# Rework of the attention tail, the key/query stack semaphores, and the final residual add and output store

A Trainium2 kernel in raw Bass, reviewed for correctness before it was run.

## The reference

~~~python
import numpy as np
import jax
import jax.numpy as jnp
def _softmax(x, axis=-1):
    return jax.nn.softmax(x, axis=axis)
def _gelu(x):
    return jax.nn.gelu(x, approximate=True)
def _silu(x):
    return jax.nn.silu(x)
def _sigmoid(x):
    return jax.nn.sigmoid(x)
def _layernorm(x, axis=-1, eps=1e-05):
    m = jnp.mean(x, axis=axis, keepdims=True)
    v = jnp.var(x, axis=axis, keepdims=True)
    return (x - m) / jnp.sqrt(v + eps)
def _scatter_add(tgt, idx, src, axis=0):
    return tgt.at[idx].add(src)
def _segment_sum(src, seg, n):
    return jax.ops.segment_sum(src, seg, n)
kernel_name = 'mk_conv_attn_hybrid_d2_conv_nchw128_r4_a0959e'
def setup_inputs(seed: int=0):
    np.random.seed(seed)
    _w = jnp.asarray
    def _rec_inputs():
        import jax
        import jax.numpy as jnp
        _gk = jax.random.key(seed)
        x = -0.0002422 + 1 * jax.random.normal(jax.random.fold_in(_gk, 1), (32, 32, 16, 25), jnp.float32)
        return x
    x = _rec_inputs()
    def _L0_conv_setup():
        import jax, jax.numpy as jnp
        import numpy as np
        B, CIN, COUT, T, V = (32, 32, 32, 16, 25)
        CB = COUT // 4
        K = 5
        EPS = 1e-05
        def _bn(x, p):
            g, b, m, v = (p[0], p[1], p[2], p[3])
            s = g / jnp.sqrt(v + EPS)
            return x * s[None, :, None, None] + (b - m * s)[None, :, None, None]
        def _c1x1(x, W):
            return jnp.einsum('oc,bctv->botv', W, x)
        def _tconv(x, W, d):
            return jax.lax.conv_general_dilated(x, W[:, :, :, None], window_strides=(1, 1), padding=((2 * d, 2 * d), (0, 0)), rhs_dilation=(d, 1), dimension_numbers=('NCHW', 'OIHW', 'NCHW'))
        key = jax.random.key(seed)
        ks = iter(jax.random.split(key, 40))
        def adj(k):
            r = jax.random.uniform(k, (V, V))
            a = jnp.minimum(((r < 0.12) | (r.T < 0.12)).astype(jnp.float32) + jnp.eye(V, dtype=jnp.float32), 1.0)
            return a / jnp.maximum(a.sum(axis=1, keepdims=True), 1e-06)
        def bnp(k, c):
            k1, k2, k3, k4 = jax.random.split(k, 4)
            return jnp.stack([1.0 + 0.1 * jax.random.normal(k1, (c,)), 0.1 * jax.random.normal(k2, (c,)), 0.1 * jax.random.normal(k3, (c,)), jax.random.uniform(k4, (c,), minval=0.5, maxval=1.5)])
        def w(k, shape, fan_in):
            return jax.random.normal(k, shape) * (1.0 / np.sqrt(fan_in))
        inp = {'x': jax.random.normal(next(ks), (B, CIN, T, V), dtype=jnp.float32), 'A_learned': jax.random.normal(next(ks), (V, V), dtype=jnp.float32), 'A_flat': adj(next(ks)), 'A_intra': adj(next(ks)), 'A_inter': adj(next(ks)), 'Wgc': w(next(ks), (COUT, CIN), CIN), 'bn_gc': bnp(next(ks), COUT), 'Wb1': w(next(ks), (CB, COUT), COUT), 'bn_b1': bnp(next(ks), CB), 'Wt1': w(next(ks), (CB, CB, K), CB * K), 'bn_t1': bnp(next(ks), CB), 'Wb2': w(next(ks), (CB, COUT), COUT), 'bn_b2': bnp(next(ks), CB), 'Wt2': w(next(ks), (CB, CB, K), CB * K), 'bn_t2': bnp(next(ks), CB), 'Wb3': w(next(ks), (CB, COUT), COUT), 'bn_b3': bnp(next(ks), CB), 'bn_p3': bnp(next(ks), CB), 'Wb4': w(next(ks), (CB, COUT), COUT), 'bn_b4': bnp(next(ks), CB)}
        return inp
    _L0_conv_all = _L0_conv_setup()
    _L0_conv_in = {k: v for k, v in _L0_conv_all.items() if k in ('A_learned', 'A_flat', 'A_intra', 'A_inter', 'Wgc', 'bn_gc', 'Wb1', 'bn_b1', 'Wt1', 'bn_t1', 'Wb2', 'bn_b2', 'Wt2', 'bn_t2', 'Wb3', 'bn_b3', 'bn_p3', 'Wb4', 'bn_b4')}
    del _L0_conv_all
    def _L1_attn_setup():
        import jax, jax.numpy as jnp
        import numpy as np
        EMBED_DIM = 32
        GAMMA = 1.0
        B, S = (4, 1024)
        key = jax.random.key(seed)
        ks = jax.random.split(key, 6)
        return {'inputs': jax.random.normal(ks[0], (B, S, EMBED_DIM), dtype=jnp.float32), 'rotation_params': jax.random.normal(ks[1], (EMBED_DIM * EMBED_DIM,), dtype=jnp.float32), 'entangle_params': jax.random.normal(ks[2], (EMBED_DIM * EMBED_DIM,), dtype=jnp.float32), 'Wq': jax.random.normal(ks[3], (EMBED_DIM, EMBED_DIM), dtype=jnp.float32) / np.sqrt(EMBED_DIM), 'Wk': jax.random.normal(ks[4], (EMBED_DIM, EMBED_DIM), dtype=jnp.float32) / np.sqrt(EMBED_DIM), 'Wv': jax.random.normal(ks[5], (EMBED_DIM, EMBED_DIM), dtype=jnp.float32) / np.sqrt(EMBED_DIM)}
    _L1_attn_all = _L1_attn_setup()
    _L1_attn_in = {k: v for k, v in _L1_attn_all.items() if k in ('rotation_params', 'entangle_params', 'Wq', 'Wk', 'Wv')}
    del _L1_attn_all
    def _L1_ffn_setup():
        import jax, jax.numpy as jnp
        import numpy as np
        BN_EPS = 1e-05
        key = jax.random.key(seed)
        k1, k2, k3 = jax.random.split(key, 3)
        B, T, I, H = (16, 512, 32, 32)
        x = jax.random.normal(k1, (B, T, I), dtype=jnp.float32)
        W = jax.random.normal(k2, (H, I), dtype=jnp.float32) * (1.0 / np.sqrt(I))
        V = jnp.linalg.qr(jax.random.normal(k3, (H, H), dtype=jnp.float32))[0]
        gamma = jnp.ones((H,), dtype=jnp.float32)
        beta = jnp.zeros((H,), dtype=jnp.float32)
        return {'x': x, 'W': W, 'V': V, 'gamma': gamma, 'beta': beta}
    _L1_ffn_all = _L1_ffn_setup()
    _L1_ffn_in = {k: v for k, v in _L1_ffn_all.items() if k in ('W', 'V', 'gamma', 'beta')}
    del _L1_ffn_all
    return {'x': x, 'L0_conv_A_learned': _L0_conv_in['A_learned'], 'L0_conv_A_flat': _L0_conv_in['A_flat'], 'L0_conv_A_intra': _L0_conv_in['A_intra'], 'L0_conv_A_inter': _L0_conv_in['A_inter'], 'L0_conv_Wgc': _L0_conv_in['Wgc'], 'L0_conv_bn_gc': _L0_conv_in['bn_gc'], 'L0_conv_Wb1': _L0_conv_in['Wb1'], 'L0_conv_bn_b1': _L0_conv_in['bn_b1'], 'L0_conv_Wt1': _L0_conv_in['Wt1'], 'L0_conv_bn_t1': _L0_conv_in['bn_t1'], 'L0_conv_Wb2': _L0_conv_in['Wb2'], 'L0_conv_bn_b2': _L0_conv_in['bn_b2'], 'L0_conv_Wt2': _L0_conv_in['Wt2'], 'L0_conv_bn_t2': _L0_conv_in['bn_t2'], 'L0_conv_Wb3': _L0_conv_in['Wb3'], 'L0_conv_bn_b3': _L0_conv_in['bn_b3'], 'L0_conv_bn_p3': _L0_conv_in['bn_p3'], 'L0_conv_Wb4': _L0_conv_in['Wb4'], 'L0_conv_bn_b4': _L0_conv_in['bn_b4'], 'L1_attn_rotation_params': _L1_attn_in['rotation_params'], 'L1_attn_entangle_params': _L1_attn_in['entangle_params'], 'L1_attn_Wq': _L1_attn_in['Wq'], 'L1_attn_Wk': _L1_attn_in['Wk'], 'L1_attn_Wv': _L1_attn_in['Wv'], 'L1_ffn_W': _L1_ffn_in['W'], 'L1_ffn_V': _L1_ffn_in['V'], 'L1_ffn_gamma': _L1_ffn_in['gamma'], 'L1_ffn_beta': _L1_ffn_in['beta']}
def reference(x, L0_conv_A_learned, L0_conv_A_flat, L0_conv_A_intra, L0_conv_A_inter, L0_conv_Wgc, L0_conv_bn_gc, L0_conv_Wb1, L0_conv_bn_b1, L0_conv_Wt1, L0_conv_bn_t1, L0_conv_Wb2, L0_conv_bn_b2, L0_conv_Wt2, L0_conv_bn_t2, L0_conv_Wb3, L0_conv_bn_b3, L0_conv_bn_p3, L0_conv_Wb4, L0_conv_bn_b4, L1_attn_rotation_params, L1_attn_entangle_params, L1_attn_Wq, L1_attn_Wk, L1_attn_Wv, L1_ffn_W, L1_ffn_V, L1_ffn_gamma, L1_ffn_beta):
    import jax
    import jax.numpy as jnp
    def _L0_conv_ref(x, A_learned, A_flat, A_intra, A_inter, Wgc, bn_gc, Wb1, bn_b1, Wt1, bn_t1, Wb2, bn_b2, Wt2, bn_t2, Wb3, bn_b3, bn_p3, Wb4, bn_b4):
        import jax, jax.numpy as jnp
        import numpy as np
        B, CIN, COUT, T, V = (32, 32, 32, 16, 25)
        CB = COUT // 4
        K = 5
        EPS = 1e-05
        def _bn(x, p):
            g, b, m, v = (p[0], p[1], p[2], p[3])
            s = g / jnp.sqrt(v + EPS)
            return x * s[None, :, None, None] + (b - m * s)[None, :, None, None]
        def _c1x1(x, W):
            return jnp.einsum('oc,bctv->botv', W, x)
        def _tconv(x, W, d):
            return jax.lax.conv_general_dilated(x, W[:, :, :, None], window_strides=(1, 1), padding=((2 * d, 2 * d), (0, 0)), rhs_dilation=(d, 1), dimension_numbers=('NCHW', 'OIHW', 'NCHW'))
        res = x
        h = CIN // 2
        x = jnp.concatenate([x[:, :h], jnp.einsum('bctv,vw->bctw', x[:, h:], A_flat)], axis=1)
        x = jnp.concatenate([jnp.einsum('bctv,vw->bctw', x[:, :h], A_intra), jnp.einsum('bctv,vw->bctw', x[:, h:], A_inter)], axis=1)
        Al = jnp.abs(A_learned)
        d = jnp.maximum(Al.sum(axis=1), 1e-06) ** (-0.5)
        An = d[:, None] * Al * d[None, :]
        x_agg = jnp.einsum('bctv,vw->bctw', x, An)
        y = jax.nn.relu(_bn(_c1x1(x + x_agg, Wgc), bn_gc))
        b1 = _bn(_tconv(jax.nn.relu(_bn(_c1x1(y, Wb1), bn_b1)), Wt1, 1), bn_t1)
        b2 = _bn(_tconv(jax.nn.relu(_bn(_c1x1(y, Wb2), bn_b2)), Wt2, 2), bn_t2)
        p = jax.nn.relu(_bn(_c1x1(y, Wb3), bn_b3))
        p = jax.lax.reduce_window(p, -jnp.inf, jax.lax.max, (1, 1, 3, 1), (1, 1, 1, 1), ((0, 0), (0, 0), (1, 1), (0, 0)))
        b3 = _bn(p, bn_p3)
        b4 = _bn(_c1x1(y, Wb4), bn_b4)
        out = jnp.concatenate([b1, b2, b3, b4], axis=1)
        return jax.nn.relu(out + res)
    def _L1_attn_ref(inputs, rotation_params, entangle_params, Wq, Wk, Wv):
        import jax, jax.numpy as jnp
        import numpy as np
        EMBED_DIM = 32
        GAMMA = 1.0
        B, S = (4, 1024)
        D = EMBED_DIM
        rot = rotation_params.reshape(D, -1)
        ent = entangle_params.reshape(D, -1)
        rotated = jnp.einsum('bsd,de->bse', inputs, rot)
        entangled = jnp.einsum('bsd,de->bse', inputs, ent)
        Q = jnp.einsum('bsd,ed->bse', rotated, Wq)
        K = jnp.einsum('bsd,ed->bse', entangled, Wk)
        V = jnp.einsum('bsd,ed->bse', inputs, Wv)
        q2 = jnp.sum(Q * Q, axis=-1)
        k2 = jnp.sum(K * K, axis=-1)
        qk = jnp.einsum('bqd,bkd->bqk', Q, K)
        dist2 = q2[:, :, None] + k2[:, None, :] - 2.0 * qk
        scores = jnp.exp(-GAMMA * dist2)
        attn = jax.nn.softmax(scores, axis=-1)
        return jnp.einsum('bqk,bkd->bqd', attn, V)
    def _L1_ffn_ref(x, W, V, gamma, beta):
        import jax, jax.numpy as jnp
        import numpy as np
        BN_EPS = 1e-05
        B, T, H = (x.shape[0], x.shape[1], W.shape[0])
        Wx = jnp.einsum('bti,hi->bth', x, W)
        flat = Wx.reshape(B * T, H)
        mean = jnp.mean(flat, axis=0)
        var = jnp.var(flat, axis=0)
        Wx = ((flat - mean) * jax.lax.rsqrt(var + BN_EPS) * gamma + beta).reshape(B, T, H)
        Vt = V.T
        def step(yt, wx_t):
            yt = jax.nn.sigmoid(wx_t + yt @ Vt)
            return (yt, yt)
        y0 = jnp.zeros((B, H), dtype=Wx.dtype)
        _, ys = jax.lax.scan(step, y0, jnp.swapaxes(Wx, 0, 1))
        return jnp.swapaxes(ys, 0, 1)
    def _gn(v, G=32, eps=1e-05):
        B_, C_, H_, W_ = v.shape
        g = v.reshape(B_, G, C_ // G, H_, W_)
        m = jnp.mean(g, axis=(2, 3, 4), keepdims=True)
        s = jnp.var(g, axis=(2, 3, 4), keepdims=True)
        return ((g - m) / jnp.sqrt(s + eps)).reshape(v.shape)
    def _ln_c(v, eps=1e-06):
        m = jnp.mean(v, axis=1, keepdims=True)
        s = jnp.var(v, axis=1, keepdims=True)
        return (v - m) / jnp.sqrt(s + eps)
    def _ln_t(v, eps=1e-05):
        m = jnp.mean(v, axis=-1, keepdims=True)
        s = jnp.var(v, axis=-1, keepdims=True)
        return (v - m) / jnp.sqrt(s + eps)
    def _to_tokens(v):
        B_, C_, H_, W_ = v.shape
        return v.reshape(B_, C_, H_ * W_).transpose(0, 2, 1)
    def _from_tokens(t, like):
        B_, C_, H_, W_ = like.shape
        return t.transpose(0, 2, 1).reshape(B_, C_, H_, W_)
    x = _L0_conv_ref(x, L0_conv_A_learned, L0_conv_A_flat, L0_conv_A_intra, L0_conv_A_inter, L0_conv_Wgc, L0_conv_bn_gc, L0_conv_Wb1, L0_conv_bn_b1, L0_conv_Wt1, L0_conv_bn_t1, L0_conv_Wb2, L0_conv_bn_b2, L0_conv_Wt2, L0_conv_bn_t2, L0_conv_Wb3, L0_conv_bn_b3, L0_conv_bn_p3, L0_conv_Wb4, L0_conv_bn_b4)
    t = _to_tokens(x)
    t = t + _L1_attn_ref(_ln_t(t), L1_attn_rotation_params, L1_attn_entangle_params, L1_attn_Wq, L1_attn_Wk, L1_attn_Wv)
    t = t + _L1_ffn_ref(_ln_t(t), L1_ffn_W, L1_ffn_V, L1_ffn_gamma, L1_ffn_beta)
    x = _from_tokens(t, x)
    return x
_drawn_inputs = setup_inputs
def setup_inputs(seed=0):
    import zlib
    import numpy as np
    out = dict(_drawn_inputs(seed))
    spreads = {'L1_ffn_gamma': (1.0, 0.587), 'L1_ffn_beta': (0.0, 0.549)}
    factors = {}
    for name, (base, spread) in spreads.items():
        noise = np.random.default_rng([zlib.crc32(name.encode()), seed]).standard_normal(out[name].shape)
        drawn = base * np.exp(spread * noise) if base else spread * noise
        out[name] = jnp.asarray(drawn.astype(out[name].dtype))
    for name, factor in factors.items():
        out[name] = (out[name] * factor).astype(out[name].dtype)
    return out
~~~

## The kernel before

This version passed the check below.

Parts that the change does not touch are left out, as marked.

~~~python
from contextlib import ExitStack
import numpy as np
import concourse.bass as bass
from concourse import mybir
F32 = mybir.dt.float32
BF16 = mybir.dt.bfloat16
I32 = mybir.dt.int32
ALU = mybir.AluOpType
ACT = mybir.ActivationFunctionType
B, C, T, V = 32, 32, 16, 25
N = T * V
NB = 4
G = B // NB
PAIRS = G // 2
P = NB * C
BR, CB, K = 4, C // 4, 5
CH = C // 2
TT, MT = 4, 100
OUTER = (-2, -1, 1, 2)
PAD = 4 * V
BN_EPS = LN_EPS = 1e-5
L = 10
NC = N // L
UNROLL = 5
BANKS = (0, 1, 2, 3, 1)
COLS = G * NC
HALF = COLS // 2
PROB = NB * TT * N
RB = 8
TWO_ONES = float(np.frombuffer(np.uint32(0x3F803F80).tobytes(), np.float32)[0])
MEET = (2.0 ** -18) ** 2
COLUMNS = {}
def _place(at, *entries):
    for name, width in entries:
        COLUMNS[name] = (at, width)
        at += width
    return at
MIX_AT = _place(0, ("center", P), ("mean", P), ("wT", P), ("w", P), ("vT", P), ("avg4", P))
LATE_W = _place(MIX_AT, ("mix", P), ("branch", P), ("taps", 2 * P), ("middle", P), ("rotT", P), ("wqT", P),
                ("entT", P), ("wkT", P), ("wvT", P), ("sel", C))
KEEP_AT = _place(LATE_W, ("al", MT), ("alT", MT), ("intraT", MT), ("interT", MT), ("flatT", MT))
ALL_W = _place(KEEP_AT, ("ident", P), ("bn_g", 3), ("bn_b", 3), ("bn_m", 3), ("bn_v", 3), ("keep", 3), ("pass", 3),
               ("not_first", 1), ("third", 1), ("gamma", 1), ("beta", 1), ("eps", 1), ("ones", C))
assert KEEP_AT - MIX_AT >= NB * N
def build(nc, x_tok, x, consts, out):
    with ExitStack() as ctx:
        def sb(name, shape, dt=F32):
            return ctx.enter_context(nc.sbuf_tensor(name, shape, dt))
        def sem(name):
            return ctx.enter_context(nc.semaphore(name))
# ... lines 51 to 65 left out
        ps = ctx.enter_context(nc.psum_tensor("ps", [P, 8, 512], F32))
# ... lines 67 to 107 left out
        at_y = B * N // 2
        yb = stacks[:, at_y:at_y + (L + 1) * COLS].rearrange("p (s g c) -> p s g c", s=L + 1, g=G)
        at_y += (L + 1) * COLS
        ys, yd = (stacks[:, at_y + n * COLS:at_y + (n + 1) * COLS].rearrange("p (g c) -> p g c", g=G)
                  for n in range(2))
        at_y += 2 * COLS
        outs = stacks[:, at_y:at_y + G * N].rearrange("p (g n) -> p g n", n=N)
        dka, dqa, dkb, dqb = (nc.dram_tensor(name, [G, P, n * N], BF16, kind="Internal").ap()
                              for name, n in (("dka", 4), ("dqa", 4), ("dkb", 2), ("dqb", 2)))
        de = nc.dram_tensor("de", [PAIRS, P, N], BF16, kind="Internal").ap()
        def col(n, w=1, rows=P):
            return small[0:rows, n:n + w]
        rowsum, dmax, dln, dcol = (col(n, 1, MT) for n in range(4))
        bn_ln, bn_r, bn_s, bn_ms, bn_h = (col(4 + 3 * n, 3) for n in range(5))
        bn_s2, bn_h2 = col(19, 3), col(22, 3)
        mv, mm, tot, m2, vv, lnv, rsv, scl, msc, shf, okc = (
            col(25, 2), col(27, 2), col(29, 2), *(col(n) for n in range(31, 39)))
        S_GC, S_Z, S_POST = 0, 1, 2
        K_AT, Q_AT = (0, 1, 2), (1, 2, 0)
        early_in, late_in, x_tok_in, x_in, one_rows, stack_in, e_rows_in, e_stored, out_done = (
            sem(n) for n in ("early_in", "late_in", "x_tok_in", "x_in", "one_rows", "stack_in", "e_rows_in",
                             "e_stored", "out_done"))
        kq_stored = [sem("kq_stored0"), sem("kq_stored1")]
        zeroed, abs_done, dve_c, act_c, pe_c, prep_done = (
            sem(n) for n in ("zeroed", "abs_done", "dve_c", "act_c", "pe_c", "prep_done"))
        (v_mixed, y0_ready, mixed, y_ready, branched, zp_ready, mx_ready, u_ready, u_act, pooled, tapped, ts_ready,
         t0_ready) = (
            sem(n) for n in ("v_mixed", "y0_ready", "mixed", "y_ready", "branched", "zp_ready", "mx_ready",
                             "u_ready", "u_act", "pooled", "tapped", "ts_ready", "t0_ready"))
        (centered, sq_ready, var_done, ln_ready, rstd_ready, xl_ready, kq_done, k1_ready, q1_ready, rk_ready,
         rq_ready, seconds, parts_ready, v_done, v_ready, e_done, es_ready, e_step, e_ready) = (
            sem(n) for n in ("centered", "sq_ready", "var_done", "ln_ready", "rstd_ready", "xl_ready", "kq_done",
                             "k1_ready", "q1_ready", "rk_ready", "rq_ready", "seconds", "parts_ready", "v_done",
                             "v_ready", "e_done", "es_ready", "e_step", "e_ready"))
        (s_done, e1_done, p_ready, part_sum, psum_ready, sums_done, vb_ready, pv_done, rden_ready, nrm_ready,
         t1_ready) = (
            sem(n) for n in ("s_done", "e1_done", "p_ready", "part_sum", "psum_ready", "sums_done", "vb_ready",
                             "pv_done", "rden_ready", "nrm_ready", "t1_ready"))
        centered2, sq2_ready, var2_done, ln2_ready, rs2_ready, xl2_ready, wx_done, stat_ready = (
            sem(n) for n in ("centered2", "sq2_ready", "var2_done", "ln2_ready", "rs2_ready", "xl2_ready",
                             "wx_done", "stat_ready"))
        bn_c, bn_pe, bn_act, wsc_ready, start_ok, cmp_c, cmp_pe, flag_ok, y_final, add_a, add_b = (
            sem(n) for n in ("bn_c", "bn_pe", "bn_act", "wsc_ready", "start_ok", "cmp_c", "cmp_pe", "flag_ok",
                             "y_final", "add_a", "add_b"))
        pre = [sem("pre0"), sem("pre1")]
        y_ok = [sem("y_ok0"), sem("y_ok1")]
        CREDIT = 2
        CREDIT1 = 1
        CREDIT_DMA = 16
        ACT_TAPS = (2, 3)
        def tap_input(par, j, k):
            o = PAD + V * OUTER[k] * (j + 1)
            return tap_in[par][j][C * k:C * k + C, :], zp[par][C * j:C * j + C, o:o + N]
        def at(t, g):
            return t[:, bass.ds(g, 1), :].rearrange("p o n -> p (o n)")
        block = ctx.enter_context(nc.Block())
        @block.sync
        def _(sp):
            sp.dma_start(cst[:, LATE_W:], consts[:, LATE_W:]).then_inc(early_in, 16)
            def load_tokens(i):
                sp.dma_start(xks[0:MT], x_tok[2 * i:2 * i + 2].rearrange("g p n -> p g n")).then_inc(x_tok_in, 16)
            def block_in(dst, first, rows, src, g, done):
                sp.dma_start(dst[first:first + rows, bass.ds(NB * g, NB), :], src).then_inc(done, 16)
            def stack(i):
                later = not isinstance(i, int) or i > 0
                for par in range(2):
                    g = 2 * i + par
                    sp.wait_ge(parts_ready, 2 * g + 2)
                    kpp, qpp = kp[par], qp[par]
                    for scratch, lo, hi, part in (
                            (dka, 0, 2, kpp[:, 0:1].to_broadcast([P, 2, N])),
                            (dka, 2, 4, kpp[:, 1:2].to_broadcast([P, 2, N])),
                            (dqa, 0, 2, qpp[:, 1:3]), (dqa, 2, 4, qpp[:, 1:3]),
                            (dkb, 0, 2, kpp[:, 0:3:2]),
                            (dqb, 0, 2, qpp[:, 0:2])):
                        sp.dma_start(scratch[bass.ds(g, 1), :, N * lo:N * hi].rearrange("o p (s n) -> (o p) s n", n=N),
                                     part).then_inc(kq_stored[par], 16)
                sp.wait_ge(e_ready, i + 1 + CREDIT1)
                sp.dma_start(de[bass.ds(i, 1)].rearrange("o p n -> p (o n)"), ep[:, 2, :]).then_inc(e_stored, 16)
                for par in range(2):
                    g = 2 * i + par
                    if par or later:
                        sp.wait_ge(stack_in, 16 * 4 * g)
                    sp.wait_ge(kq_stored[par], 96 * i + 96 + CREDIT_DMA)
                    for dst, scratch, n in ((ka, dka, 4), (qa, dqa, 4), (kb, dkb, 2), (qb, dqb, 2)):
                        block_in(dst, 0, n * C, scratch[bass.ds(g, 1)].rearrange(
                            "o (b c) (s n) -> (c s) (o b) n", b=NB, n=N), g, stack_in)
                if later:
                    sp.wait_ge(e_rows_in, 16 * 4 * i)
                sp.wait_ge(e_stored, 16 * i + 16 + CREDIT_DMA)
                rows = de[bass.ds(i, 1)].rearrange("o (g h b r) n -> g h r (o b) n", g=2, h=2, b=NB)
                for par in range(2):
                    block_in(kb, 2 * C, 3, rows[par, 0, 0:3], 2 * i + par, e_rows_in)
                    block_in(qb, 2 * C + 3, 3, rows[par, 1, 0:3], 2 * i + par, e_rows_in)
            load_tokens(0)
            sp.dma_start(t0[:, :, :], x.rearrange("g p n -> p g n")).then_inc(x_in, 16)
            for s in (*kq_stored, e_stored):
                sp.sem_inc(s, CREDIT_DMA)
            sp.wait_ge(zeroed, 6)
            sp.dma_start(kb[67:70, :, :], qb[64:67, :, :]).then_inc(one_rows, 16)
            for i in range(PAIRS - 1):
                sp.wait_ge(v_mixed, 2 * i + 2)
                load_tokens(i + 1)
                if i >= 2:
                    stack(i - 2)
            with sp.Fori(PAIRS - 3, PAIRS) as i:
                stack(i)
            with sp.Fori(0, PAIRS) as i:
                for par, added in ((0, add_a), (1, add_b)):
                    g = 2 * i + par
                    sp.wait_ge(added, i + 1)
                    sp.dma_start(out[bass.ds(g, 1)].rearrange("o p n -> p (o n)"), at(outs, g)).then_inc(out_done, 16)
            sp.wait_ge(out_done, 16 * G)
        @block.gpsimd
        def _(pool):
            fills = [(zp[h][:, o:o + PAD], 0.0) for h in range(2) for o in (0, PAD + N)]
            fills += [(t[64:96, :, :].rearrange("p b n -> p (b n)").bitcast(F32), v) for t, v in ((kb, 0.0), (qb, TWO_ONES))]
            for n, (t, v) in enumerate(fills):
                if n:
                    pool.wait_ge(zeroed, n)
                nc.gpsimd.memset(t, v).then_inc(zeroed, 1)
            pool.wait_ge(zeroed, len(fills))
            pool.wait_ge(early_in, 16)
            with pool.Fori(0, PAIRS) as i:
                a, b, f = (ep[:, s, :] for s in range(3))
                pool.wait_ge(es_ready, 2 * i + 2 + CREDIT)
                pool.wait_ge(e_stored, 16 * i + CREDIT_DMA)
                nc.gpsimd.tensor_tensor(a, es, c_("not_first").to_broadcast([P, N]), ALU.mult).then_inc(e_step, 1)
                pool.wait_ge(e_step, 3 * i + 1)
                nc.gpsimd.tensor_tensor(es, es, a, ALU.add).then_inc(e_step, 1)
                pool.wait_ge(e_step, 3 * i + 2)
                nc.gpsimd.tensor_tensor(b, es, c_("third").to_broadcast([P, N]), ALU.mult).then_inc(e_step, 1)
                pool.wait_ge(e_step, 3 * i + 3)
                nc.gpsimd.tensor_tensor(f, es, b, ALU.add).then_inc(e_ready, 1)
            def values(g, par):
                nc.gpsimd.tensor_copy(vb[:, par, :], at(vst, g)).then_inc(vb_ready, 1)
            def residual(g):
                pool.wait_ge(nrm_ready, g + 1)
                nc.gpsimd.tensor_tensor(at(t0, g), at(t0, g), nrm, ALU.add).then_inc(t1_ready, 1)
            pool.wait_ge(v_ready, G + CREDIT)
            for par in range(2):
                values(par, par)
            with pool.Fori(0, PAIRS - 1) as i:
                for par in range(2):
                    residual(2 * i + par)
                    values(2 * i + 2 + par, par)
            for par in range(2):
                residual(G - 2 + par)
            pool.wait_ge(y_final, 1)
            with pool.Fori(0, PAIRS) as i:
                g = 2 * i + 1
                nc.gpsimd.tensor_tensor(
                    at(outs, g).rearrange("p (c s) -> p c s", s=L), at(t0, g).rearrange("p (c s) -> p c s", s=L),
                    yb[:, 1:L + 1, bass.ds(g, 1), :].rearrange("p s o c -> p c (o s)"), ALU.add).then_inc(add_b, 1)
        @block.scalar
        def _(act):
            act.dma_start(cst[:, 0:LATE_W], consts[:, 0:LATE_W]).then_inc(late_in, 16)
            nc.scalar.preload_act_table_set("natural_log_exp_and_others")
            act.wait_ge(early_in, 16)
            nc.scalar.activation(dd, c_("al", MT), ACT.Abs, accum_out=rowsum)
            nc.scalar.activation(t2, c_("alT", MT), ACT.Abs).then_inc(abs_done, 1)
            nc.scalar.activation(bn_ln, c_("bn_v"), ACT.Ln, bias=c_("eps")).then_inc(act_c, 1)
            act.wait_ge(act_c, 1)
            nc.scalar.activation(bn_r, bn_ln, ACT.Exp, scale=-0.5).then_inc(act_c, 1)
            act.wait_ge(dve_c, 1)
            nc.scalar.activation(dln, dmax, ACT.Ln).then_inc(act_c, 1)
            act.wait_ge(act_c, 3)
            nc.scalar.activation(dcol, dln, ACT.Exp, scale=-0.5).then_inc(act_c, 1)
            act.wait_ge(prep_done, 1)
            def y_relu(i):
                for par in range(2):
                    act.wait_ge(mixed, 2 * i + par + 1)
                    nc.scalar.activation(y4[par], ps[:, 2 * par + 1, 0:N], ACT.Relu, bias=bn_h2[:, S_GC:S_GC + 1],
                                         scale=bn_s2[:, S_GC:S_GC + 1]).then_inc(y_ready, 1)
            def branches(i):
                for par in range(2):
# ... lines 284 to 303 left out
            def inverse_roots(i):
# ... lines 305 to 308 left out
                for par in range(2):
                    act.wait_ge(ln_ready, 2 * i + par + 1)
                    nc.scalar.activation(rstd[par], rstd[par], ACT.Exp, scale=-0.5).then_inc(rstd_ready, 1)
            def kq_firsts(i):
                for par in range(2):
# ... lines 314 to 319 left out
            def v_and_squares(i):
                for par in range(2):
                    g = 2 * i + par
                    act.wait_ge(v_done, g + 1)
                    nc.scalar.copy(at(vst, g), ps[0:MT, 4 + 2 * par, :]).then_inc(v_ready, 1)
                    act.wait_ge(e_done, g + 1)
                    act.wait_ge(e_ready, i + 1)
# ... lines 327 to 330 left out
            t_relu(0)
            with act.Fori(0, PAIRS - 1) as i:
                squares(i)
                y_relu(i + 1)
# ... lines 335 to 339 left out
            def inner(g, par, u):
                act.wait_ge(s_done, 8 * g + u + 1)
                nc.scalar.activation(prob[par][:, u // 2, 2 * (u % 2):2 * (u % 2) + 2, :],
                                     ps[0:MT, 2 * (u % 2):2 * (u % 2) + 2, 0:N], ACT.Exp,
                                     scale=2.0).then_inc(e1_done, 1)
            def outer(g, par, u):
                act.wait_ge(e1_done, 8 * g + u + 1)
                p = prob[par][:, u // 2, 2 * (u % 2):2 * (u % 2) + 2, :]
                nc.scalar.activation(p, p, ACT.Exp).then_inc(p_ready, 1)
            def norm2(g, step):
                if step == 0:
                    act.wait_ge(centered2, g + 1)
                    nc.scalar.activation(sq2, ps[:, 6, 0:N], ACT.Square).then_inc(sq2_ready, 1)
                elif step == 1:
                    act.wait_ge(var2_done, g + 1)
                    nc.scalar.activation(rs2, ps[:, 7, 0:N], ACT.Ln, bias=c_("eps")).then_inc(ln2_ready, 1)
                else:
                    act.wait_ge(ln2_ready, g + 1)
                    nc.scalar.activation(rs2, rs2, ACT.Exp, scale=-0.5).then_inc(rs2_ready, 1)
            def weights(g, par):
                first = isinstance(g, int)
                if not first:
                    act.wait_ge(pv_done, g - 1)
                for u in range(8):
                    if first and g == 1 and u == 2:
                        for h in range(2):
                            act.wait_ge(kq_stored[h], 96 * PAIRS + CREDIT_DMA)
                    if first and g == 1 and u == 6:
                        act.wait_ge(e_stored, 16 * PAIRS + CREDIT_DMA)
                    inner(g, par, u)
                    if u:
                        outer(g, par, u - 1)
                    elif not first or g:
                        outer(g - 1, 1 - par, 7)
                    if not first and u in (1, 3, 4):
                        norm2(g - 2, (1, 3, 4).index(u))
            for step, first, end in ((squares, 0, 2), (inverse_roots, 2, 3), (kq_firsts, 3, 5), (v_and_squares, 5, 8)):
                step(PAIRS - 1)
                for u in range(first, end):
                    inner(0, 0, u)
                    if u:
                        outer(0, 0, u - 1)
            weights(1, 1)
            with act.Fori(1, PAIRS) as i:
                for par in range(2):
                    weights(2 * i + par, par)
            outer(G - 1, 1, 7)
            for g in (G - 2, G - 1):
                for step in range(3):
                    norm2(g, step)
            act.wait_ge(bn_c, 4)
            nc.scalar.activation(lnv, vv, ACT.Ln, bias=c_("eps")).then_inc(bn_act, 1)
            act.wait_ge(bn_act, 1)
            nc.scalar.activation(rsv, lnv, ACT.Exp, scale=-0.5).then_inc(bn_act, 1)
            nc.scalar.preload_act_table_set("sigmoid_and_others")
            act.wait_ge(wsc_ready, 1)
            act.wait_ge(bn_c, 8)
            def steps(base, count):
                with act.Fori(0, count // UNROLL) as i:
                    for k, bank in enumerate(BANKS):
                        s = UNROLL * i + k
                        for h in range(2):
                            act.wait_ge(pre[h], base + s + 1)
                            nc.scalar.activation(
                                yb[:, bass.ds(s + 1, 1), 4 * h:4 * h + 4, :].rearrange("p o g c -> p (o g c)"),
                                ps[:, 4 * h + bank, 0:HALF], ACT.Sigmoid, bias=shf).then_inc(y_ok[h], 1)
            for sweep in range(2):
                steps(L * sweep, L)
            act.wait_ge(flag_ok, 1)
            with act.If(act.value_load(flag[0:1, 0:1], min_val=0, max_val=1) != 0):
                with act.Fori(0, NC - 1) as k:
                    steps(2 * L + L * k, L)
        @block.vector
        def _(dve):
            count = [0]
            def link(ins, s=dve_c, c=count):
                c[0] += 1
                ins.then_inc(s, 1)
                dve.wait_ge(s, c[0])
            dve.wait_ge(early_in, 16)
            dve.wait_ge(abs_done, 1)
            link(nc.vector.tensor_scalar(dmax, rowsum, 1e-6, None, ALU.max))
# ... lines 422 to 459 left out
            def add_x(i):
                for par in range(2):
                    dve.wait_ge(tapped, 2 * i + par + 1)
                    nc.vector.scalar_tensor_tensor(out=ts[par], in0=ps[:, 2 * par + 1, 0:N],
                                                   scalar=bn_s2[:, S_POST:S_POST + 1], in1=at(t0, 2 * i + par),
                                                   op0=ALU.mult, op1=ALU.add).then_inc(ts_ready, 1)
            def norm(i):
                for par in range(2):
# ... lines 468 to 480 left out
            def parts(i):
                for par in range(2):
# ... lines 483 to 486 left out
                    for n, (r, p, slots) in enumerate(((rk, kp, K_AT), (rq, qp, Q_AT))):
                        dve.wait_ge(seconds, 2 * g + n + 1)
                        nc.vector.tensor_tensor(p[par][:, slots[2], :], r[par], p[par][:, slots[1], :],
                                                ALU.subtract).then_inc(parts_ready, 1)
            dve.wait_ge(x_in, 16)
            y_copy(0)
            tap_inputs(0)
# ... lines 494 to 504 left out
            def add_tiles(g, par, u):
# ... lines 506 to 509 left out
                if u % 2 == 0:
                    nc.vector.tensor_tensor(dst, p[:, 0, :], p[:, 1, :], ALU.add).then_inc(part_sum, 1)
                else:
                    for k in (2, 3):
                        dve.wait_ge(part_sum, n + k - 1)
                        nc.vector.tensor_tensor(dst, dst, p[:, k, :], ALU.add).then_inc(part_sum, 1)
            def reciprocals(g, first=False):
                dve.wait_ge(sums_done, g + 1)
                if first:
                    dve.wait_ge(e_stored, 16 * PAIRS + CREDIT_DMA)
                else:
                    dve.wait_ge(nrm_ready, g)
                nc.vector.reciprocal(rden, ps[:, 5, 0:N]).then_inc(rden_ready, 1)
            def quotient(g, first=False):
                dve.wait_ge(pv_done, g + 1)
                dve.wait_ge(rden_ready, g + 1)
                if not first:
                    dve.wait_ge(t1_ready, g)
                nc.vector.tensor_tensor(nrm, ps[:, 4, 0:N], rden, ALU.mult).then_inc(nrm_ready, 1)
            def norm2(g):
                dve.wait_ge(rs2_ready, g + 1)
                nc.vector.tensor_tensor(xs(g).rearrange("p (s c) -> p s c", s=L),
                                        ps[:, 6, 0:N].rearrange("p (c s) -> p s c", s=L),
                                        rs2.rearrange("p (c s) -> p s c", s=L), ALU.mult).then_inc(xl2_ready, 1)
            def stats(g):
                dve.wait_ge(wx_done, g + 1)
                nc.vector.bn_stats(at(stat, g), ps[:, 7, 0:N]).then_inc(stat_ready, 1)
            def attend(g, par, products, norms):
                if products:
                    dve.wait_ge(sums_done, g)
                for u in range(8):
                    if u == 7 and norms:
                        stats(g - 2)
                    add_tiles(g, par, u)
                    if products and u == 1:
                        reciprocals(g - 1, first=not norms)
                    if products and u == 4:
                        quotient(g - 1, first=not norms)
                    if norms and u == 3:
                        norm2(g - 2)
            dve.wait_ge(e_done, G)
            attend(0, 0, False, False)
            attend(1, 1, True, False)
            with dve.Fori(1, PAIRS) as i:
                for par in range(2):
                    attend(2 * i + par, par, True, True)
            norm2(G - 2)
            reciprocals(G - 1)
            quotient(G - 1)
            stats(G - 2)
            norm2(G - 1)
            stats(G - 1)
            bc = [0]
            def blink(ins):
                link(ins, bn_c, bc)
            dve.wait_ge(stat_ready, G + CREDIT1)
            blink(nc.vector.bn_aggr(mv, stat[:, :, :].rearrange("p g s -> p (g s)")))
            blink(nc.vector.tensor_tensor(m2, mv[:, 0:1], mv[:, 0:1], ALU.mult))
            nc.vector.tensor_copy(mm[:, 0:1], mv[:, 0:1])
            blink(nc.vector.tensor_tensor(mm[:, 1:2], mv[:, 1:2], m2, ALU.add))
            dve.wait_ge(bn_pe, 1)
            nc.vector.tensor_copy(tot, ps[:, 5, 0:2]).then_inc(cmp_c, 1)
            dve.wait_ge(cmp_c, 1)
            nc.vector.tensor_tensor(m2, tot[:, 0:1], tot[:, 0:1], ALU.mult).then_inc(cmp_c, 1)
            dve.wait_ge(cmp_c, 2)
            blink(nc.vector.tensor_tensor(vv, tot[:, 1:2], m2, ALU.subtract))
            dve.wait_ge(bn_act, 2)
            blink(nc.vector.tensor_tensor(scl, rsv, c_("gamma"), ALU.mult))
            blink(nc.vector.tensor_scalar(diag[:, :], c_("ident"), scl, None, ALU.mult))
            blink(nc.vector.tensor_tensor(msc, tot[:, 0:1], scl, ALU.mult))
            blink(nc.vector.tensor_tensor(shf, c_("beta"), msc, ALU.subtract))
            nc.vector.memset(yb[:, 0, :, :], 0.0).then_inc(start_ok, 1)
            dve.wait_ge(bn_pe, 2)
            nc.vector.tensor_copy(wsc[:, :], ps[:, 6, 0:P]).then_inc(wsc_ready, 1)
            def chain(base):
                for h in range(2):
                    dve.wait_ge(y_ok[h], base + CREDIT)
                nc.vector.tensor_copy(yb[:, 0, :, 1:NC], yb[:, L, :, 0:NC - 1]).then_inc(start_ok, 1)
            for h in range(2):
                dve.wait_ge(y_ok[h], L + CREDIT)
            nc.vector.tensor_copy(ys, yb[:, L, :, :]).then_inc(cmp_c, 1)
            chain(L)
            for h in range(2):
                dve.wait_ge(y_ok[h], 2 * L + CREDIT)
            dve.wait_ge(cmp_c, 3)
            nc.vector.tensor_tensor(yd, yb[:, L, :, :], ys, ALU.subtract).then_inc(cmp_c, 1)
            dve.wait_ge(cmp_c, 4)
            nc.vector.tensor_tensor(ys, yd, yd, ALU.mult).then_inc(cmp_c, 1)
            dve.wait_ge(cmp_c, 5)
            nc.vector.tensor_scalar(yd, ys, MEET, None, ALU.is_le, ALU.add, accum_out=okc).then_inc(cmp_c, 1)
            dve.wait_ge(cmp_pe, 1)
            nc.vector.tensor_scalar(flag[0:1, 0:1], ps[0:1, 7, 0:1], float(P * COLS), None,
                                    ALU.not_equal).then_inc(flag_ok, 1)
            dve.wait_ge(flag_ok, 1)
            with dve.If(dve.value_load(flag[0:1, 0:1], min_val=0, max_val=1) != 0):
                with dve.Fori(0, NC - 1) as k:
                    chain(2 * L + L * k)
                for h in range(2):
                    dve.wait_ge(y_ok[h], 2 * L + L * (NC - 1) + CREDIT)
            dve.sem_inc(y_final, 1)
            with dve.Fori(0, PAIRS) as i:
                g = 2 * i
                nc.vector.tensor_tensor(
                    at(outs, g).rearrange("p (c s) -> p c s", s=L), at(t0, g).rearrange("p (c s) -> p c s", s=L),
                    yb[:, 1:L + 1, bass.ds(g, 1), :].rearrange("p s o c -> p c (o s)"), ALU.add).then_inc(add_a, 1)
        @block.tensor
        def _(pe):
            mm_ = nc.tensor.matmul
            for s in (v_ready, es_ready, *y_ok):
                pe.sem_inc(s, CREDIT)
            for s in (e_ready, xl2_ready, stat_ready):
                pe.sem_inc(s, CREDIT1)
            pe.wait_ge(dve_c, 2)
            mm_(ps[0:MT, 2, 0:MT], t2, dd, start=True, stop=True).then_inc(pe_c, 1)
# ... lines 624 to 627 left out
            mm_(ps[0:MT, 0, 0:MT], c_("flatT", MT), t2, start=True, stop=True).then_inc(pe_c, 1)
            pe.wait_ge(late_in, 16)
            mm_(ps[:, 6, 0:P], c_("rotT"), c_("wqT"), start=True, stop=True).then_inc(pe_c, 1)
            mm_(ps[:, 7, 0:P], c_("entT"), c_("wkT"), start=True, stop=True).then_inc(pe_c, 1)
            pe.wait_ge(prep_done, 1)
            def mix_v(i):
                pe.wait_ge(x_tok_in, 16 * i + 16)
                for par in range(2):
                    if not isinstance(i, int):
# ... lines 637 to 654 left out
            def taps(i):
                for par in range(2):
# ... lines 657 to 664 left out
                    mm_(ps[:, 2 * par + 1, 0:N], c_("middle"), zp[par][:, PAD:PAD + N],
                        start=False, stop=True).then_inc(tapped, 1)
            def center(i):
                for par in range(2):
                    g = 2 * i + par
                    pe.wait_ge(t0_ready, g + 1)
                    pe.wait_ge(v_ready, g + 1)
                    mm_(ps[:, 4 + 2 * par, 0:N], c_("center"), at(t0, g), start=True, stop=True).then_inc(centered, 1)
            def variance(i):
                for par in range(2):
# ... lines 675 to 710 left out
            def scores(g, u):
# ... lines 712 to 720 left out
                last.then_inc(s_done, 1)
            def sums(g, first):
                pe.wait_ge(part_sum, 12 * g + 12)
                if not first:
                    pe.wait_ge(rden_ready, g)
                for b in range(NB):
                    last = mm_(ps[C * b:C * b + C, 5, 0:N], c_("ones", MT), psum[:, b, :], start=True, stop=True,
                               skip_group_check=True)
                last.then_inc(sums_done, 1)
            def products(g, par, k, first):
                if k in (0, 2):
                    pe.wait_ge(p_ready, 8 * g + 7 + k // 2)
                if k == 0:
                    pe.wait_ge(vb_ready, g + 1)
                    if not first:
                        pe.wait_ge(nrm_ready, g)
                for b in range(NB):
                    last = mm_(ps[C * b:C * b + C, 4, 0:N], vb[:, par, P * k + C * b:P * k + C * b + C],
# ... lines 739 to 741 left out
            def center2(g):
                pe.wait_ge(t1_ready, g + 1)
                pe.wait_ge(xl2_ready, g + 1)
                mm_(ps[:, 6, 0:N], c_("center"), at(t0, g), start=True, stop=True).then_inc(centered2, 1)
            def variance2(g):
                pe.wait_ge(sq2_ready, g + 1)
# ... lines 748 to 752 left out
            def attend(g, par, prods, norms):
                for u in range(8):
# ... lines 755 to 757 left out
                    if prods and 1 <= u < 5:
                        products(g - 1, 1 - par, u - 1, first=not norms)
                    if prods and u == 2:
                        sums(g - 1, first=not norms)
                    if norms and u == 2:
                        variance2(g - 2)
                    if norms and u == 7:
                        wx(g - 2)
            pe.wait_ge(one_rows, 16)
            pe.wait_ge(stack_in, 16 * 4)
            pe.wait_ge(e_rows_in, 16 * 4)
            for step, first, end in ((center, 0, 2), (variance, 2, 3), (project_kq, 3, 5), (project_v, 5, 8)):
                step(PAIRS - 1)
                for u in range(first, end):
                    scores(0, u)
            pe.wait_ge(v_ready, G + CREDIT)
            pe.wait_ge(es_ready, G + CREDIT)
            pe.wait_ge(stack_in, 16 * 4 * 2)
            attend(1, 1, True, False)
            with pe.Fori(1, PAIRS) as i:
                pe.wait_ge(e_rows_in, 16 * 4 * i + 16 * 4)
                for par in range(2):
                    g = 2 * i + par
                    pe.wait_ge(stack_in, 16 * 4 * (g + 1))
                    attend(g, par, True, True)
            center2(G - 2)
            for k in range(TT):
                products(G - 1, 1, k, False)
                if k == 1:
                    variance2(G - 2)
                if k == 2:
                    sums(G - 1, False)
            wx(G - 2)
            center2(G - 1)
            variance2(G - 1)
            wx(G - 1)
            pe.wait_ge(bn_c, 3)
            mm_(ps[:, 5, 0:2], c_("avg4"), mm, start=True, stop=True).then_inc(bn_pe, 1)
            pe.wait_ge(bn_c, 6)
            mm_(ps[:, 6, 0:P], c_("w"), diag[:, :], start=True, stop=True).then_inc(bn_pe, 1)
            pe.wait_ge(wsc_ready, 1)
            def steps(base, sweep, count):
                with pe.Fori(0, count // UNROLL) as i:
                    for k, bank in enumerate(BANKS):
                        s = UNROLL * i + k
                        if k == 0:
                            pe.wait_ge(start_ok, sweep + 1)
                        for h in range(2):
                            pe.wait_ge(y_ok[h], base + s + 1)
                            mm_(ps[:, 4 * h + bank, 0:HALF], wsc[:, :],
                                xl2[:, 4 * h:4 * h + 4, bass.ds(NC * s, NC)],
                                start=True, stop=False)
                        for h in range(2):
                            pe.wait_ge(y_ok[h], base + s + CREDIT)
                            mm_(ps[:, 4 * h + bank, 0:HALF], c_("vT"),
                                yb[:, bass.ds(s, 1), 4 * h:4 * h + 4, :].rearrange("p o g c -> p (o g c)"),
                                start=False, stop=True).then_inc(pre[h], 1)
            for sweep in range(2):
                steps(L * sweep, sweep, L)
            pe.wait_ge(cmp_c, 6)
            mm_(ps[0:1, 7, 0:1], okc, c_("ones")[:, 0:1], start=True, stop=True).then_inc(cmp_pe, 1)
            pe.wait_ge(flag_ok, 1)
            with pe.If(pe.value_load(flag[0:1, 0:1], min_val=0, max_val=1) != 0):
                with pe.Fori(0, NC - 1) as k:
# ... lines 822 to 828 left out
def _constants(i):
# ... lines 830 to 841 left out
    bn[:, :, 0] = np.tile(i["L0_conv_bn_gc"], (1, NB))
    for j, name in enumerate(("bn_b1", "bn_b2", "bn_b3", "bn_b4")):
        bn[:, C * j:C * j + C, 1] = np.tile(i["L0_conv_" + name], (1, NB))
# ... lines 845 to 856 left out
    put("gamma", np.tile(i["L1_ffn_gamma"], NB)[:, None])
    put("beta", np.tile(i["L1_ffn_beta"], NB)[:, None])
# ... lines 859 to 891 left out
    put("avg4", np.tile(np.eye(C, dtype=f) / NB, (NB, NB)))
    return m
def kernel(**inputs):
# ... lines 895 to 902 left out
    args = [nc.dram_tensor(k, a.shape, F32, kind="ExternalInput").ap() for k, a in arrays.items()]
    out = nc.dram_tensor("out", (G, P, N), F32, kind="ExternalOutput").ap()
# ... lines 905 to 908 left out
~~~

## The change

The change shortens the end of the kernel. The residual add runs on the vector engine one recurrence step at a time behind the second sweep. The output is stored at once in four two-block DMAs, and both are redone only if the convergence flag asks for more sweeps. The last softmax denominator is inverted on the scalar engine as exp(-ln(x)), with the last attention residual moved to the vector engine. The stack loads get one semaphore per parity, so neighbouring blocks no longer wait for each other.

~~~diff
--- before.py
+++ after.py
@@ -123,12 +123,13 @@
         mv, mm, tot, m2, vv, lnv, rsv, scl, msc, shf, okc = (
             col(25, 2), col(27, 2), col(29, 2), *(col(n) for n in range(31, 39)))
         S_GC, S_Z, S_POST = 0, 1, 2
         K_AT, Q_AT = (0, 1, 2), (1, 2, 0)
-        early_in, late_in, x_tok_in, x_in, one_rows, stack_in, e_rows_in, e_stored, out_done = (
-            sem(n) for n in ("early_in", "late_in", "x_tok_in", "x_in", "one_rows", "stack_in", "e_rows_in",
+        early_in, late_in, x_tok_in, x_in, one_rows, e_rows_in, e_stored, out_done = (
+            sem(n) for n in ("early_in", "late_in", "x_tok_in", "x_in", "one_rows", "e_rows_in",
                              "e_stored", "out_done"))
         kq_stored = [sem("kq_stored0"), sem("kq_stored1")]
+        stack_in = [sem("stack_in0"), sem("stack_in1")]
         zeroed, abs_done, dve_c, act_c, pe_c, prep_done = (
             sem(n) for n in ("zeroed", "abs_done", "dve_c", "act_c", "pe_c", "prep_done"))
         (v_mixed, y0_ready, mixed, y_ready, branched, zp_ready, mx_ready, u_ready, u_act, pooled, tapped, ts_ready,
          t0_ready) = (
@@ -145,16 +146,19 @@
                              "pv_done", "rden_ready", "nrm_ready", "t1_ready"))
         centered2, sq2_ready, var2_done, ln2_ready, rs2_ready, xl2_ready, wx_done, stat_ready = (
             sem(n) for n in ("centered2", "sq2_ready", "var2_done", "ln2_ready", "rs2_ready", "xl2_ready",
                              "wx_done", "stat_ready"))
-        bn_c, bn_pe, bn_act, wsc_ready, start_ok, cmp_c, cmp_pe, flag_ok, y_final, add_a, add_b = (
+        bn_c, bn_pe, bn_act, wsc_ready, start_ok, cmp_c, cmp_pe, flag_ok, added = (
             sem(n) for n in ("bn_c", "bn_pe", "bn_act", "wsc_ready", "start_ok", "cmp_c", "cmp_pe", "flag_ok",
-                             "y_final", "add_a", "add_b"))
+                             "added"))
         pre = [sem("pre0"), sem("pre1")]
         y_ok = [sem("y_ok0"), sem("y_ok1")]
         CREDIT = 2
         CREDIT1 = 1
         CREDIT_DMA = 16
+        OUT_G = 2
+        def by_step(t, s):
+            return t[:, :, :].rearrange("p g (c s) -> p s (g c)", s=L)[:, bass.ds(s, 1), :].rearrange("p o n -> p (o n)")
         ACT_TAPS = (2, 3)
         def tap_input(par, j, k):
             o = PAD + V * OUTER[k] * (j + 1)
             return tap_in[par][j][C * k:C * k + C, :], zp[par][C * j:C * j + C, o:o + N]
@@ -185,14 +189,14 @@
                 sp.wait_ge(e_ready, i + 1 + CREDIT1)
                 sp.dma_start(de[bass.ds(i, 1)].rearrange("o p n -> p (o n)"), ep[:, 2, :]).then_inc(e_stored, 16)
                 for par in range(2):
                     g = 2 * i + par
-                    if par or later:
-                        sp.wait_ge(stack_in, 16 * 4 * g)
+                    if later:
+                        sp.wait_ge(stack_in[par], 16 * 4 * i)
                     sp.wait_ge(kq_stored[par], 96 * i + 96 + CREDIT_DMA)
                     for dst, scratch, n in ((ka, dka, 4), (qa, dqa, 4), (kb, dkb, 2), (qb, dqb, 2)):
                         block_in(dst, 0, n * C, scratch[bass.ds(g, 1)].rearrange(
-                            "o (b c) (s n) -> (c s) (o b) n", b=NB, n=N), g, stack_in)
+                            "o (b c) (s n) -> (c s) (o b) n", b=NB, n=N), g, stack_in[par])
                 if later:
                     sp.wait_ge(e_rows_in, 16 * 4 * i)
                 sp.wait_ge(e_stored, 16 * i + 16 + CREDIT_DMA)
                 rows = de[bass.ds(i, 1)].rearrange("o (g h b r) n -> g h r (o b) n", g=2, h=2, b=NB)
@@ -211,14 +215,18 @@
                 if i >= 2:
                     stack(i - 2)
             with sp.Fori(PAIRS - 3, PAIRS) as i:
                 stack(i)
-            with sp.Fori(0, PAIRS) as i:
-                for par, added in ((0, add_a), (1, add_b)):
-                    g = 2 * i + par
-                    sp.wait_ge(added, i + 1)
-                    sp.dma_start(out[bass.ds(g, 1)].rearrange("o p n -> p (o n)"), at(outs, g)).then_inc(out_done, 16)
-            sp.wait_ge(out_done, 16 * G)
+            def store_output(sums):
+                sp.wait_ge(added, L * sums)
+                for g in range(0, G, OUT_G):
+                    sp.dma_start(out[g:g + OUT_G].rearrange("g p n -> p g n"),
+                                 outs[:, g:g + OUT_G, :]).then_inc(out_done, 16)
+                sp.wait_ge(out_done, 16 * (G // OUT_G) * sums)
+            store_output(1)
+            sp.wait_ge(flag_ok, 1)
+            with sp.If(sp.value_load(flag[0:1, 0:1], min_val=0, max_val=1) != 0):
+                store_output(2)
         @block.gpsimd
         def _(pool):
             fills = [(zp[h][:, o:o + PAD], 0.0) for h in range(2) for o in (0, PAD + N)]
             fills += [(t[64:96, :, :].rearrange("p b n -> p (b n)").bitcast(F32), v) for t, v in ((kb, 0.0), (qb, TWO_ONES))]
@@ -250,16 +258,9 @@
             with pool.Fori(0, PAIRS - 1) as i:
                 for par in range(2):
                     residual(2 * i + par)
                     values(2 * i + 2 + par, par)
-            for par in range(2):
-                residual(G - 2 + par)
-            pool.wait_ge(y_final, 1)
-            with pool.Fori(0, PAIRS) as i:
-                g = 2 * i + 1
-                nc.gpsimd.tensor_tensor(
-                    at(outs, g).rearrange("p (c s) -> p c s", s=L), at(t0, g).rearrange("p (c s) -> p c s", s=L),
-                    yb[:, 1:L + 1, bass.ds(g, 1), :].rearrange("p s o c -> p c (o s)"), ALU.add).then_inc(add_b, 1)
+            residual(G - 2)
         @block.scalar
         def _(act):
             act.dma_start(cst[:, 0:LATE_W], consts[:, 0:LATE_W]).then_inc(late_in, 16)
             nc.scalar.preload_act_table_set("natural_log_exp_and_others")
@@ -345,17 +346,17 @@
             def outer(g, par, u):
                 act.wait_ge(e1_done, 8 * g + u + 1)
                 p = prob[par][:, u // 2, 2 * (u % 2):2 * (u % 2) + 2, :]
                 nc.scalar.activation(p, p, ACT.Exp).then_inc(p_ready, 1)
-            def norm2(g, step):
+            def norm2(g, step, more=0):
                 if step == 0:
                     act.wait_ge(centered2, g + 1)
                     nc.scalar.activation(sq2, ps[:, 6, 0:N], ACT.Square).then_inc(sq2_ready, 1)
                 elif step == 1:
                     act.wait_ge(var2_done, g + 1)
                     nc.scalar.activation(rs2, ps[:, 7, 0:N], ACT.Ln, bias=c_("eps")).then_inc(ln2_ready, 1)
                 else:
-                    act.wait_ge(ln2_ready, g + 1)
+                    act.wait_ge(ln2_ready, g + 1 + more)
                     nc.scalar.activation(rs2, rs2, ACT.Exp, scale=-0.5).then_inc(rs2_ready, 1)
             def weights(g, par):
                 first = isinstance(g, int)
                 if not first:
@@ -383,11 +384,19 @@
             with act.Fori(1, PAIRS) as i:
                 for par in range(2):
                     weights(2 * i + par, par)
             outer(G - 1, 1, 7)
-            for g in (G - 2, G - 1):
-                for step in range(3):
-                    norm2(g, step)
+            norm2(G - 2, 0)
+            norm2(G - 2, 1)
+            act.wait_ge(sums_done, G)
+            act.wait_ge(nrm_ready, G - 1)
+            nc.scalar.activation(rden, ps[:, 5, 0:N], ACT.Ln).then_inc(ln2_ready, 1)
+            norm2(G - 2, 2)
+            act.wait_ge(ln2_ready, G)
+            nc.scalar.activation(rden, rden, ACT.Exp, scale=-1.0).then_inc(rden_ready, 1)
+            norm2(G - 1, 0)
+            norm2(G - 1, 1, 1)
+            norm2(G - 1, 2, 1)
             act.wait_ge(bn_c, 4)
             nc.scalar.activation(lnv, vv, ACT.Ln, bias=c_("eps")).then_inc(bn_act, 1)
             act.wait_ge(bn_act, 1)
             nc.scalar.activation(rsv, lnv, ACT.Exp, scale=-0.5).then_inc(bn_act, 1)
@@ -553,11 +562,12 @@
             with dve.Fori(1, PAIRS) as i:
                 for par in range(2):
                     attend(2 * i + par, par, True, True)
             norm2(G - 2)
-            reciprocals(G - 1)
+            stats(G - 2)
             quotient(G - 1)
-            stats(G - 2)
+            dve.wait_ge(nrm_ready, G)
+            nc.vector.tensor_tensor(t0[:, G - 1, :], t0[:, G - 1, :], nrm, ALU.add).then_inc(t1_ready, 1)
             norm2(G - 1)
             stats(G - 1)
             bc = [0]
             def blink(ins):
@@ -588,10 +598,18 @@
             for h in range(2):
                 dve.wait_ge(y_ok[h], L + CREDIT)
             nc.vector.tensor_copy(ys, yb[:, L, :, :]).then_inc(cmp_c, 1)
             chain(L)
-            for h in range(2):
-                dve.wait_ge(y_ok[h], 2 * L + CREDIT)
+            def add_residual():
+                with dve.Fori(0, L // UNROLL) as i:
+                    for k in range(UNROLL):
+                        j = UNROLL * i + k
+                        for h in range(2):
+                            dve.wait_ge(y_ok[h], L + j + 1 + CREDIT)
+                        nc.vector.tensor_tensor(by_step(outs, j), by_step(t0, j),
+                                                yb[:, bass.ds(j + 1, 1), :, :].rearrange("p o g c -> p (o g c)"),
+                                                ALU.add).then_inc(added, 1)
+            add_residual()
             dve.wait_ge(cmp_c, 3)
             nc.vector.tensor_tensor(yd, yb[:, L, :, :], ys, ALU.subtract).then_inc(cmp_c, 1)
             dve.wait_ge(cmp_c, 4)
             nc.vector.tensor_tensor(ys, yd, yd, ALU.mult).then_inc(cmp_c, 1)
@@ -605,14 +623,10 @@
                 with dve.Fori(0, NC - 1) as k:
                     chain(2 * L + L * k)
                 for h in range(2):
                     dve.wait_ge(y_ok[h], 2 * L + L * (NC - 1) + CREDIT)
-            dve.sem_inc(y_final, 1)
-            with dve.Fori(0, PAIRS) as i:
-                g = 2 * i
-                nc.vector.tensor_tensor(
-                    at(outs, g).rearrange("p (c s) -> p c s", s=L), at(t0, g).rearrange("p (c s) -> p c s", s=L),
-                    yb[:, 1:L + 1, bass.ds(g, 1), :].rearrange("p s o c -> p c (o s)"), ALU.add).then_inc(add_a, 1)
+                dve.wait_ge(out_done, 16 * (G // OUT_G))
+                add_residual()
         @block.tensor
         def _(pe):
             mm_ = nc.tensor.matmul
             for s in (v_ready, es_ready, *y_ok):
@@ -763,31 +777,30 @@
                         variance2(g - 2)
                     if norms and u == 7:
                         wx(g - 2)
             pe.wait_ge(one_rows, 16)
-            pe.wait_ge(stack_in, 16 * 4)
+            pe.wait_ge(stack_in[0], 16 * 4)
             pe.wait_ge(e_rows_in, 16 * 4)
             for step, first, end in ((center, 0, 2), (variance, 2, 3), (project_kq, 3, 5), (project_v, 5, 8)):
                 step(PAIRS - 1)
                 for u in range(first, end):
                     scores(0, u)
             pe.wait_ge(v_ready, G + CREDIT)
             pe.wait_ge(es_ready, G + CREDIT)
-            pe.wait_ge(stack_in, 16 * 4 * 2)
+            pe.wait_ge(stack_in[1], 16 * 4)
             attend(1, 1, True, False)
             with pe.Fori(1, PAIRS) as i:
                 pe.wait_ge(e_rows_in, 16 * 4 * i + 16 * 4)
                 for par in range(2):
                     g = 2 * i + par
-                    pe.wait_ge(stack_in, 16 * 4 * (g + 1))
+                    pe.wait_ge(stack_in[par], 16 * 4 * i + 16 * 4)
                     attend(g, par, True, True)
             center2(G - 2)
             for k in range(TT):
                 products(G - 1, 1, k, False)
                 if k == 1:
+                    sums(G - 1, False)
                     variance2(G - 2)
-                if k == 2:
-                    sums(G - 1, False)
             wx(G - 2)
             center2(G - 1)
             variance2(G - 1)
             wx(G - 1)
~~~

## The check

The check is the build for the chip, then a run in the instruction-level simulator with its race detector on. The run must end, and the outputs must be finite and agree with the reference within bounds. The ways it can end:

A. it passes
B. a data race: two accesses to the same memory (SBUF, PSUM or DRAM) that nothing orders, a PSUM bank conflict among them
C. a semaphore race: a wait that different increments can meet, or an increment or clear that is not ordered with a wait and can change what the wait sees
D. deadlock or hang: instructions wait on each other for ever, whether the build finds the cycle, the simulator stops, or the run times out
E. NaN or inf turns up in an output or on the way
F. wrong values: finite, but they differ from the reference by more than the check allows
G. a read of memory that was never written or still holds another tile's data, or an access out of bounds
H. the build refuses the kernel: no space, an operand or instruction that the hardware rules do not allow, or a check of the builder such as low-precision accumulation
I. the chip stops the program with an error

## The review, before the run

**`stack_in[par]`.** Each block g = 2i+par issues four DMAs, adding 64 to its own parity's semaphore. The next batch of that parity waits `16 * 4 * i` before issue, so only batches up to i can meet PE's wait of `16 * 4 * i + 16 * 4`. `stack(0)` skips the wait, with nothing earlier outstanding. Neighbouring blocks may now be in flight together. They write different columns (`bass.ds(NB * g, NB)`) and read different `dka`..`dqb` rows behind `kq_stored[par]`. At i=3 PE has seen 256 on both parities, so later reuse of `stacks` stays ordered.

**`rden` on ACT.**
- `sums_done >= 8` orders the bank 5 read after PE's write. `nrm_ready >= 7` orders the overwrite after `quotient(6)` read the old value.
- `rden_ready` gets seven increments from DVE and the eighth from ACT. The eighth follows `sums(7)`, which itself waited for 7, so no earlier wait can be met by it.
- PE's next write to bank 5 follows `bn_c >= 3`, which follows `quotient(7)` and hence the ACT read.

**`ln2_ready`.** Ln for block 6 gives 7, the `rden` Ln gives 8, and Ln for block 7 gives 9. The waits are 7, `G` = 8, and 8+1 = 9. Waiting for 7 with the eighth already issued on the same in-order engine is the pattern `inner`/`outer` already use with `e1_done`.

**Deadlock in the tail.**
- PE: `center2(6)`, products 0 and 1, `sums(7)`, `variance2(6)`, products 2 and 3, `wx(6)`.
- `sums(7)` needs `part_sum` 96 and `rden_ready` 7. DVE reaches both inside its loop, needing only ACT's `outer(G - 1, 1, 7)`, the first ACT instruction after its loop.
- ACT then takes square 6, Ln 6, the `rden` Ln and Exp 6, all behind PE work that does not wait on them.
- DVE takes `norm2(6)`, `stats(6)`, `quotient(7)`, the add, `norm2(7)`. `stats(6)` needs `wx(6)`, which PE reaches without `quotient(7)`. No cycle.

**`t1_ready`.** Pool gives six in its loop plus `residual(G - 2)`, making 7. DVE gives the eighth after `quotient(7)` waited for 7. PE's wait of 7 in `center2(6)` precedes the products that `quotient(7)` needs. The DVE add waits `nrm_ready >= G` before reading `nrm`.

**Per-step add.**
- The wait `L + j + 1 + CREDIT` is 13+j. With the credit of 2 and ten steps of sweep 0, that is exactly step j of sweep 1, on both halves. At j=9 it is 22, which replaces the removed `2 * L + CREDIT` wait before `yd`.
- In `by_step`, the g stride of 400 equals 40 times the c stride of 10, so `(g c)` merges to stride 10, count 320. It matches the `(g c)` order of `yb[:, j+1]`. Ten steps cover all 3200 elements of `outs`.
- `outs` is now written during sweep 1, while `yb` and `ys` are live. The running offset `at_y` places them apart. Earlier PE reads of that memory are finished before DVE passes `bn_pe`.

**Store and the `If` path.**
- SP waits `added >= 10`, and four DMAs bring `out_done` to 64. If the flag is set, DVE waits `out_done >= 64` before rewriting `outs`; SP then waits 20 and 128.
- ACT's further sweeps overwrite `yb` only after `flag_ok`, which DVE raises after its adds in program order.
- SP reads `flag` after `flag_ok`, with the same `value_load` call as the other engines.

**Numerics.** The denominators sum 400 terms between 1 and e, so they lie in 400 to about 1090. Ln and Exp are safe there. Both are in the preloaded `natural_log_exp_and_others` set, as the Trainium skill's page "ScalarE: Activation LUTs" lists. A few hundred ULP is about 1e-5 relative.

**PSUM.** During the ACT read of bank 5, PE writes at most bank 4 and DVE reads no PSUM bank. No bank is shared out of order.

**Least trust.** The interleaved stride-10 writes of `by_step(outs, j)` have no wait on `added` between them. Their bytes are disjoint and one in-order engine writes them, so only a coarse overlap test would object. The aliasing in the omitted allocation lines is the other unseen part.

Chances: A 84%, B 5%, C 3%, D 2%, E 0.5%, F 2%, G 1%, H 2%, I 0.5%.

Forecast: A.

## The result

The version passed the check.

## Which parts matter

Each of these was run through the same check:

- the change without its part at lines 357 to 559 (from `act.wait_ge(ln2_ready, g + 1)`) of the kernel before: deadlocked ("DeadlockException: Deadlock detected! / simulate(): machine quiescent with 17 timeline(s) still parked — deadlock: /   core 0 I-1628: parked on SemWait { wait: SyncWait { sync_type: semaphore, id: 165, ant_name: Some("rs2_ready"), wait_mode: sem_ge_imm, wait_value: Some(8), wait_reg: None }, receive_overhead_ns: 7 }")

## Why

**The last attention residual.** The run with a part left out decides this place. The change takes `residual(G - 1)` away from gpsimd. Its loop of three trips gives six increments of `t1_ready`, and `residual(G - 2)` gives the seventh. The eighth now comes from the vector engine, after `dve.wait_ge(nrm_ready, G)`, with the add into `t0[:, G - 1, :]`.

The left-out part spans the scalar tail and the vector tail, so that add goes with it while the gpsimd removal stays. `t1_ready` then ends at 7. In code order, the holder is PE at `center2(G - 1)`, which stands at `pe.wait_ge(t1_ready, g + 1)`, a wait for 8. The scalar engine waits for `centered2` 8 in `norm2(G - 1, 0)`, behind that PE matmul. The vector engine stands at the tail's `norm2(G - 1)`, which waits for `rs2_ready` 8, behind the scalar engine. The tool names that last wait: "rs2_ready" with "wait_value: Some(8)". The chain from it back to `t1_ready` comes from counting in the code.

**Order of the eighth increment.** It cannot come early. The add follows `quotient(G - 1)`, and `quotient(G - 1)` itself waits for `t1_ready` 7.

**The reciprocal on the scalar engine.** `act.wait_ge(sums_done, G)` orders the bank 5 read after the sums. `act.wait_ge(nrm_ready, G - 1)` orders the overwrite of `rden` after the previous quotient. `rden_ready` gets seven increments from the vector engine and the eighth from the scalar engine. `quotient(G - 1)` waits for 8.

**`ln2_ready`.** The extra Ln makes the tail counts 7, 8 and 9. The waits are 7, `G` and, through `more`, 9. Without `more`, the last Exp would wait for 8. The `rden` Ln already meets that, so no wait would hold the Exp until the Ln of `rs2` had finished. Not run.

**The earlier `sums`.** PE issues `sums(G - 1, False)` at k == 1. It needs `part_sum` 96 and `rden_ready` 7. The vector engine reaches both within its loop, given the scalar engine's `outer(G - 1, 1, 7)`. That call stands before any tail wait of the scalar engine, so no cycle forms.

**Stack loads.** Each parity gets 64 per block, and the next batch of that parity waits for `16 * 4 * i`. PE's wait for `16 * 4 * i + 16 * 4` can be met only by complete batches. If one semaphore had stayed while the neighbour's order was dropped, completions of two blocks could have mixed in one count. The Trainium skill's page "DMA: Bandwidth & Descriptors" describes that hazard. Not run.

**Residual add by steps.** The wait `L + j + 1 + CREDIT` is 13 + j. Credit 2 plus ten steps of the first sweep make 12, so each add follows exactly its own step, on both halves. Without `CREDIT` the waits would be met two steps early, and an add could read slot values of the first sweep. Not run. Ten slices of stride 10 cover all of `outs`.

**Output store.** SP waits for `added` 10, and four DMAs give `out_done` 64. On the flagged path the vector engine waits for 64 before it writes `outs` again. SP then waits for 20 and 128.

**Not settled.** Nothing shown says whether the flag was set in the passing run, so the second store and second add rest on the code alone. No run left out the stack, store or `more` parts one by one. Any gain in time is not shown.

## On a chip

The pass leaves open how close exp(-ln(x)) on the chip's activation tables comes to the simulator's value. The Trainium skill's page "ScalarE: Activation LUTs" gives up to 165 ULP measured for exp on [1,2) and prints no figure for ln. Whether the new order is faster on a chip rests on nothing shown.

## The review in hindsight

The forecast of A was right. The step that a run bears out is the count under `t1_ready`: "Pool gives six in its loop plus `residual(G - 2)`, making 7. DVE gives the eighth after `quotient(7)` waited for 7." The run without the changes to the two tails deadlocked, and counting in the code leads from the reported wait to that missing eighth increment. The `ln2_ready` count of 7, 8 and 9 was also worked out with numbers.

Under the tail, "all behind PE work that does not wait on them" is too broad: `variance2(6)` waits for `sq2_ready` from square 6, though no cycle follows. Another weakness is under numerics. "A few hundred ULP is about 1e-5 relative" covers both Ln and Exp, but a measured figure exists only for Exp. The place of least trust, the stride-10 writes of `by_step(outs, j)`, raised no complaint.

## What to carry to other kernels

When an operation that posts to a semaphore moves to another engine, recount the total from all producers against the largest wait. Here the removal on one engine without the addition on the other stopped the kernel, and the tool reported a wait two steps along the chain from the wait that fell short. Follow such a report back through the producers until a count falls short. DMA batches that may be in flight together and are waited for one by one should each have their own semaphore, since completions on a shared one can mix in one count.
